# A change to a kernel

A Trainium2 kernel in raw Bass. Each change is traced through the code before it is run; then its result is given, and at the end why.

## The inputs

The reference program's inputs, by name, type and shape:

~~~text
x: float32 [2, 512, 128]
ctx_1024: float32 [2, 77, 128]
mask_Bx1xSxS2_if1: int32 [2, 1, 512, 77]
g_xattn: float32 [4]
g_ffn: float32 [4]
L0_xattn_Wq: float32 [128, 128]
L0_xattn_bq: float32 [128]
L0_xattn_Wo: float32 [128, 128]
L0_xattn_bo: float32 [128]
L0_ffn_w1: float32 [128, 512]
L0_ffn_b1: float32 [512]
L0_ffn_w2: float32 [512, 128]
L0_ffn_b2: float32 [128]
L1_xattn_Wq: float32 [128, 128]
L1_xattn_bq: float32 [128]
L1_xattn_Wk: float32 [128, 8]
L1_xattn_bk: float32 [8]
L1_xattn_Wv: float32 [128, 8]
L1_xattn_bv: float32 [8]
L1_xattn_Wo: float32 [128, 128]
L1_xattn_bo: float32 [128]
L1_ffn_gate_w: float32 [16, 128]
L1_ffn_w_gate_up: float32 [16, 128, 128]
L1_ffn_w_down: float32 [16, 64, 128]
L1_ffn_shared_w_gate: float32 [352, 128]
L1_ffn_shared_w_up: float32 [352, 128]
L1_ffn_shared_w_down: float32 [128, 352]
L1_ffn_shared_gate_w: float32 [1, 128]
L2_xattn_wq: float32 [128, 128]
L2_xattn_bq: float32 [128]
L2_xattn_wk: float32 [128, 128]
L2_xattn_bk: float32 [128]
L2_xattn_wv: float32 [128, 128]
L2_xattn_bv: float32 [128]
L2_xattn_wo: float32 [128, 128]
L2_xattn_bo: float32 [128]
L2_ffn_router_w: float32 [32, 128]
L2_ffn_router_b: float32 [32]
L2_ffn_weights1: float32 [32, 128, 32]
L2_ffn_bias1: float32 [32, 32]
L2_ffn_weights2: float32 [32, 32, 128]
L2_ffn_bias2: float32 [32, 128]
L3_xattn_Wq: float32 [128, 128]
L3_xattn_Wk: float32 [128, 128]
L3_xattn_Wv: float32 [128, 128]
L3_xattn_gru_wi: float32 [384, 128]
L3_xattn_gru_wh: float32 [384, 128]
L3_xattn_gru_bi: float32 [384]
L3_xattn_gru_bh: float32 [384]
L3_xattn_slot_norm_w: float32 [128]
L3_xattn_input_norm_w: float32 [128]
L3_ffn_rhs: float32 [128, 128]
~~~

## The kernel

This version passes the check below. Parts that the changes do not touch are left out, as marked.

~~~python
from contextlib import ExitStack
import numpy as np
import concourse.bass as bass
from concourse import mybir
ALU = mybir.AluOpType
ACT = mybir.ActivationFunctionType
AX = mybir.AxisListType
F32 = mybir.dt.float32
F32R = mybir.dt.float32r
BF16 = mybir.dt.bfloat16
I32 = mybir.dt.int32
P = 128
B = 2
S = 512
D = 128
T = S // P
CTX = 77
H = 16
DH = D // H
LANES = 4
# ... lines 21 to 27 left out
NJ = -(-GK // P)
GKP = NJ * P
BANKS = 8
# ... lines 31 to 33 left out
SHC = [(i, min(P, SH - i)) for i in range(0, SH, P)]
# ... lines 35 to 37 left out
ITERS = 3
MASKED = -(2.0 ** 100)
ROUND = 1.5 * 2.0 ** 23
LN_EPS, RMS_EPS = 1e-5, 1e-6
# ... lines 42 to 59 left out
    at, out = 0, {}
# ... lines 61 to 65 left out
LAG = 0
PREFER_STREAM = 0.0, 0.037, 0.293
# ... lines 68 to 74 stand in the diff
    def __init__(self, stream, phase, args, on, side, after, takes):
        self.stream, self.phase, self.args = stream, phase, args
        self.on, self.side, self.after, self.takes = on, side, after, list(takes.items())
        self.ends = []
def stream_steps(b):
    out = []
    def step(phase, *args, on=False, side=False, after=(), **takes):
        out.append(Step(b, phase, args, on, side, after, takes))
# ... lines 83 to 98 left out
    def norm(stage):
        step("norm", stage, dve=1.2, pool=1.2)
        step("norm_end", stage, dve=1.05 if stage < 7 else 3.6)
    def attention(stage, layer):
# ... lines 103 to 105 left out
        for t in range(T):
            step("maxima", layer, t, on=t < T - 1, pe=0.4 if layer else 0.9, dve=1.55,
                 after=[(PREPARATION, "keys_in", layer)] + ([] if layer else [(PREPARATION, "mask_parts")]))
# ... lines 109 to 111 left out
        for j in range(NJ):
            step("values", layer, j, on=j < NJ - 1, pe=1.75, **({"act": 1.2} if j == NJ - 1 else {}),
                 after=[(PREPARATION, "values_in", layer), (b, "scores", layer, j)])
# ... lines 115 to 146 left out
    for c in range(C2 + OPEN):
        if c < C2:
            step("hidden2", c, on=True, pe=0.86)
        if c == OPEN - 1:
            step("choice_turn", pe=0.43, act=0.5, dve=0.4, after=[(b, "router")])
        if c >= OPEN:
            step("choose", c - OPEN, on=True, pe=0.22, **{"act" if (c - OPEN) % 2 else "dve": 0.6})
# ... lines 154 to 174 stand in the diff
    return out
def schedule():
    streams = [stream_steps(b) for b in range(B + 1)]
    steps = {(st.stream, st.phase, *st.args): st for stream in streams for st in stream}
    orders = {"pe": [], "act": [], "dve": [], "pool": []}
    free = dict.fromkeys(orders, 0.0)
    banks = BankTurn()
    drained = {}
    done_at = [0.0, LAG, 0.0]
    def begin(st, earlier):
        engine = st.takes[len(st.ends)][0]
        if any(engine in [e for e, _ in other.takes[len(other.ends):]] for other in earlier):
# ... lines 187 to 206 left out
    while any(streams):
# ... lines 208 to 220 left out
        _, at, st = best
        engine, us = st.takes[len(st.ends)]
        if engine == "pe":
            banks.take(st.phase, units_of(st.phase, st.stream, st.args), st.stream, drained)
        free[engine] = at + us
        st.ends.append(at + us)
        for name, reader in finished_by(st.phase, st.stream, st.args):
            if reader == engine:
                drained[name] = at + us
        orders[engine].append((st.phase, st.stream, st.args))
        if len(st.ends) == len(st.takes):
            streams[st.stream].remove(st)
            if not st.side:
                done_at[st.stream] = max(done_at[st.stream], st.ends[0 if st.on else -1])
# ... lines 235 to 258 stand in the diff
def units_of(phase, b, args):
    if phase == "keys_in":
# ... lines 261 to 263 left out
    if phase == "masks":
        return [(("mask_t", i), "act") for i in range(B)]
# ... lines 266 to 272 stand in the diff
        return [(("max", args[0], b, args[1], g), "dve") for g in range(LANES)]
    if phase == "scores":
# ... lines 275 to 286 left out
        return [(("e_w", b, args[0]), "dve")]
    if phase == "down1":
# ... lines 289 to 322 stand in the diff
        self.psum, self.filled, self.drained = psum, filled, drained
        self.bank_of, self.before, self.filled_at, self.drained_at = {}, {}, {}, {}
        for phase, b, args in ORDERS["pe"]:
            for name, _ in units_of(phase, b, args):
# ... lines 327 to 329 left out
        for engine in ("act", "dve"):
            count = 0
            for phase, b, args in ORDERS[engine]:
                for name, reader in finished_by(phase, b, args):
                    if reader == engine:
                        count += 1
                        self.drained_at[name] = self.drained[reader], count
        assert self.filled_at.keys() == self.bank_of.keys() == self.drained_at.keys()
    def bank(self, *name):
        return self.psum[:, self.bank_of[name], :]
    def full(self, *name):
        return self.filled, self.filled_at[name]
    def emptied(self, *name):
        return self.drained_at[name]
    def reused(self, *name):
        return self.before[name] is not None
    def free(self, *name):
        return self.drained_at[self.before[name]]
def program(nc, a, out):
    with ExitStack() as ctx:
        def sb(name, shape, dt=F32):
            return ctx.enter_context(nc.sbuf_tensor(name, shape, dt))
        def sem(name):
            return ctx.enter_context(nc.semaphore(name))
# ... lines 354 to 366 left out
        def w(pack, name):
            lo, hi = columns(PACKS[pack])[0][name]
            return packs[pack][:, lo:hi]
        def col(name, i=0):
            lo = cols_at[name][0] + i
            return cols[:, lo:lo + 1]
# ... lines 373 to 382 left out
            lo, hi = halves_at[name]
            return halves[:, lo:hi]
# ... lines 385 to 391 stand in the diff
        gain = sb("gain", [P, 8])
        gbias = sb("gbias", [P, 4, D])
# ... lines 394 to 404 left out
        pn = sb("pn", [CTX, B, D])
        p_ss = sb("p_ss", [CTX, B])
# ... lines 407 to 416 stand in the diff
        rscale_b = sb("rscale_b", [P, D])
        stats = sb("stats", [P, B, T, 6])
        mv = sb("mv", [P, B, T, 2])
        nw = sb("nw", [P, B, 3, T])
        xn = sb("xn", [P, B, T, D])
        xn_t = sb("xn_t", [P, B, S])
# ... lines 423 to 425 left out
        q_t, q_u = q[:, :, 0, :], q[:, :, 1, :]
# ... lines 427 to 430 left out
        wide = sb("wide", [P, B, max(C1 + len(SHC), LANES * NJ), S])
# ... lines 432 to 435 left out
        route = sb("route", [P, B, 5, T, E2])
        route_s = sb("route_s", [P, B, 8, T])
# ... lines 438 to 452 stand in the diff
        filled = sem("bank_filled")
        drained = {"act": sem("bank_drained_by_act"), "dve": sem("bank_drained_by_dve")}
        consts_made = sem("consts_made")
        zeros_made = sem("zeros_made")
        dve_step = sem("dve_step")
# ... lines 458 to 463 stand in the diff
        keys_hi_ready = sem("keys_hi_ready")
        keys_lo_ready = sem("keys_lo_ready")
        mask_b_ready = sem("mask_b_ready")
        p_ss_ready = sem("p_ss_ready")
        pn_ready = sem("pn_ready")
        rq_ready = sem("rq_ready")
        def per_half(name):
            return [sem(f"{name}_{b}") for b in range(B)]
        var_ready = per_half("var_ready")
        xn_rstd_ready = per_half("xn_rstd_ready")
        xn_ready = per_half("xn_ready")
# ... lines 475 to 479 left out
        comb_ready = per_half("comb_ready")
        hot_ready = per_half("hot_ready")
        nothot_ready = per_half("nothot_ready")
# ... lines 483 to 491 stand in the diff
        stored = sem("stored")
        banks = Banks(psum, filled, drained)
        BIASED = {0: 0, 1: 1, 2: 2, 4: 3}
        GAIN_OF = [0, 4, 1, 5, 2, 6, 3, 7]
# ... lines 496 to 538 left out
        def _(pool):
            G = nc.gpsimd
            steps = [0]
            def link(ins):
                steps[0] += 1
                ins.then_inc(pool_step, 1)
                pool.wait_ge(pool_step, steps[0])
            def norm(b, stage):
# ... lines 547 to 550 left out
            def bias(b, stage):
                if stage == 0:
                    pool.wait_ge(*banks.emptied("obias", PREPARATION))
                pool.wait_ge(xn_ready[b], T * (stage + 1))
                G.tensor_tensor(x[:, b, :, :], x[:, b, :, :],
                                gbias[:, BIASED[stage]:BIASED[stage] + 1, :].broadcast_to([P, T, D]),
                                ALU.add).then_inc(bias_added[b], 1)
# ... lines 558 to 579 stand in the diff
        def _(pe):
            def start_unit(*name):
                if banks.reused(*name):
                    pe.wait_ge(*banks.free(*name))
                return banks.bank(*name)
            def mm(out_, lhs, rhs, start=True, stop=True, **kw):
                return nc.tensor.matmul(out_, lhs, rhs, start=start, stop=stop, **kw)
            def keep_warm(bk, phase):
                for _ in range(FILLERS.get(phase, 0)):
                    mm(bk, ident16, halves[:, 0:S])
            def keys_in(b, layer):
# ... lines 591 to 617 left out
            def slots_in(b, i):
# ... lines 619 to 624 left out
                elif i == 2:
                    pe.wait_ge(loaded["attn3"], 16)
                    pe.wait_ge(*banks.emptied("pn_t"))
                    for name, weights in (("kproj", "wk"), ("vproj", "wv")):
                        bk = start_unit(name)
                        mm(bk[:, 0:B * CTX], w("attn3", weights), pn_t[:, :]).then_inc(filled, 1)
                elif i == 3:
                    bk = start_unit("kq")
                    pe.wait_ge(*banks.emptied("kproj"))
# ... lines 634 to 647 stand in the diff
                    pe.wait_ge(loaded["consts"], 16)
                    pe.wait_ge(consts_made, 1)
                for t in range(T):
                    pe.wait_ge(xn_ready[b], T * stage + t + 1)
                    last = nc.tensor.transpose(bk[:, t * P:(t + 1) * P], (y if stage == 7 else xn)[:, b, t, :], ident)
                last.then_inc(filled, 1)
            def query(b, layer):
                bk = start_unit("q", layer, b)
                pe.wait_ge(*banks.emptied("xn_t", 2 * layer, b))
                mm(bk, w(f"attn{layer}", "wq")[:, 0:D], xn_t[:, b, :]).then_inc(filled, 1)
# ... lines 658 to 794 left out
            def router(b):
# ... lines 796 to 801 left out
            def choice_turn(b):
# ... lines 803 to 807 left out
            def hidden2(b, c):
                bk = start_unit("h2", b, c)
                if c == 0:
                    pe.wait_ge(loaded["ffn2"], 16)
                    pe.wait_ge(*banks.emptied("xn_t", 5, b))
                mm(bk, w("ffn2", "w1")[:, c * P:(c + 1) * P], xn_t[:, b, :], stop=False)
            def choose(b, c):
                if c == 0:
                    pe.wait_ge(nothot_ready[b], 1)
                mm(banks.bank("h2", b, c), sel2[:, c * P:(c + 1) * P], nothot_t[:, b, :], start=False).then_inc(filled, 1)
            def down2(b):
# ... lines 819 to 882 stand in the diff
                pe.wait_ge(*banks.emptied("rq_t"))
                pe.wait_ge(*banks.emptied("xn_t", 7, b))
# ... lines 885 to 887 left out
            mine = {"keys_in": keys_in, "values_in": values_in, "out_bias": out_bias, "masks": masks, "slots_in": slots_in,
                    "turn": turn, "query": query, "maxima": maxima, "max_rows": max_rows, "scores": scores, "values": values,
# ... lines 890 to 898 stand in the diff
        def _(act):
            A = nc.scalar
            steps = [0]
            def link(ins):
                steps[0] += 1
                ins.then_inc(act_step, 1)
                act.wait_ge(act_step, steps[0])
            def empty(dst, fn, name, rows_=P, cols_=512, **kw):
                act.wait_ge(*banks.full(*name))
                A.activation(dst, banks.bank(*name)[0:rows_, 0:cols_], fn, **kw).then_inc(drained["act"], 1)
            def keys_out(layer):
                act.wait_ge(*banks.full("k", layer))
                A.activation(k_t[:, layer, :, :].rearrange("p b k -> p (b k)"), banks.bank("k", layer)[:, 0:B * CTX],
                             ACT.Identity, bias=col(f"bk{layer}")).then_inc(drained["act"], 1)
            def round_(name, dst):
                lo, hi = rounded_at[name]
                A.activation(dst[:, :], rounded_in[:, lo:hi], ACT.Copy).then_inc(rounded_ready, 1)
            def keys_in(b, layer):
# ... lines 917 to 922 left out
            def out_bias(b):
                act.wait_ge(loaded["rows"], 16)
                A.activation(gain[:, :], row("g"), ACT.Tanh).then_inc(gain_ready, 1)
            def slots_in(b, i):
                if i == 0:
# ... lines 928 to 936 stand in the diff
                    last.then_inc(p_ss_ready, 1)
                elif i == 1:
# ... lines 939 to 953 stand in the diff
                 .then_inc(q_hi_ready[b], 1)
            def max_rows(b, layer):
                empty(mx_t[:, b, :], ACT.Copy, ("max_t", layer, b))
# ... lines 957 to 987 left out
            def choice_turn(b):
                empty(hot_t[:, b, :], ACT.Copy, ("hot_t", b), E2)
            def choose(b, c):
                if c % 2:
                    empty(wide[:, b, c, :], ACT.Relu, ("h2", b, c), bias=col("bias1", c))
            def down2(b):
# ... lines 994 to 1025 stand in the diff
        def _(dve):
            V = nc.vector
            steps = [0]
            def link(ins):
                steps[0] += 1
                ins.then_inc(dve_step, 1)
                dve.wait_ge(dve_step, steps[0])
            def norm(b, stage):
# ... lines 1034 to 1041 left out
            def norm_end(b, stage):
# ... lines 1043 to 1051 left out
                amax, scale, inverse = (route_s[:, b, i, :] for i in (2, 3, 4))
# ... lines 1053 to 1062 left out
            def flat(tile):
                return tile.rearrange("p t d -> p (t d)")
            def add_out(b, stage):
                dve.wait_ge(*banks.full("out", stage, b))
                if stage in BIASED:
                    dve.wait_ge(bias_added[b], BIASED[stage] + 1)
                g = GAIN_OF[stage]
                V.scalar_tensor_tensor(flat(x[:, b, :, :]), banks.bank("out", stage, b), gain[:, g:g + 1],
                                       flat(x[:, b, :, :]), ALU.mult, ALU.add).then_inc(drained["dve"], 1)
                dve.wait_ge(*banks.emptied("out", stage, b))
            def keys_in(b, layer):
# ... lines 1074 to 1135 left out
                    link(V.tensor_reduce(rscale[:, 0:1], w("attn3", "rhs_t"), AX.X, ALU.max, apply_absolute_value=True))
                    link(V.tensor_scalar(rscale[:, 1:2], rscale[:, 0:1], 1e-12, 1.0 / 127.0, ALU.max, ALU.mult))
                    link(V.reciprocal(rscale[:, 2:3], rscale[:, 1:2]))
                    link(V.tensor_scalar(rq[:, :], w("attn3", "rhs_t"), rscale[:, 2:3], ROUND, ALU.mult, ALU.add))
# ... lines 1140 to 1142 left out
                    V.tensor_scalar(kq[:, :], banks.bank("kq")[:, 0:B * CTX], col("w_slot"), D ** -0.5, ALU.mult,
                                    ALU.mult).then_inc(drained["dve"], 1)
                elif i == 4:
                    dve.wait_ge(*banks.full("rq_t"))
                    V.tensor_scalar(rhs_q[:, :], banks.bank("rq_t")[:, 0:D], -127.0, None, ALU.max)\
# ... lines 1148 to 1246 left out
            def router(b):
                rev = const("rev32").unsqueeze(1).broadcast_to([P, T, E2])
                dve.wait_ge(*banks.full("router", b))
                V.tensor_tensor(lg[:, b, :, :], banks.bank("router", b)[:, 0:T * E2].rearrange("p (t e) -> p t e", t=T),
                                row("router_b").unsqueeze(1).broadcast_to([P, T, E2]), ALU.add)\
                 .then_inc(drained["dve"], 1)
                dve.wait_ge(*banks.emptied("router", b))
                largest(b, lg[:, b, :, :], E2, route_s[:, b, 0, :], route[:, b, 3, :, :], rev)\
                    .then_inc(hot_ready[b], 1)
            def choice_turn(b):
                dve.wait_ge(zeros_made, 1)
                dve.wait_ge(*banks.emptied("hot_t", b))
                V.tensor_scalar(nothot_t[0:E2, b, :], hot_t[:, b, :], 1.0, -MASKED, ALU.subtract, ALU.mult)\
                 .then_inc(nothot_ready[b], 1)
            def choose(b, c):
                if c % 2 == 0:
# ... lines 1263 to 1311 stand in the diff
                    V.tensor_scalar(lhs_q[:, b, :], banks.bank("xn_t", 7, b), -127.0, None, ALU.max)\
                     .then_inc(drained["dve"], 1)
            def quantised(b):
                g = GAIN_OF[7]
                dve.wait_ge(*banks.emptied("rscale"))
                dve.wait_ge(*banks.full("out", 7, b))
# ... lines 1318 to 1320 left out
                last.then_inc(drained["dve"], 1)
                dve.wait_ge(*banks.emptied("out", 7, b))
                V.scalar_tensor_tensor(flat(x[:, b, :, :]), flat(xn[:, b, :, :]), gain[:, g:g + 1],
                                       flat(x[:, b, :, :]), ALU.mult, ALU.add).then_inc(x_final[b], 1)
            mine = {"norm": norm, "norm_end": norm_end, "keys_in": keys_in, "mask_parts": mask_parts, "values_in": values_in,
                    "out_bias": out_bias, "slots_in": slots_in, "query": query, "maxima": maxima, "sum_rows": sum_rows, "spread": spread,
# ... lines 1327 to 1334 stand in the diff
def _constants():
# ... lines 1336 to 1338 left out
    head, key = pair // CTX, pair % CTX
# ... lines 1340 to 1358 left out
def _side_by_side(m, n=P):
    k = -(-m.shape[0] // n)
    full = np.zeros((k * n,) + m.shape[1:], m.dtype)
# ... lines 1362 to 1366 left out
    filled = lambda m, n: np.concatenate([m, np.zeros(m.shape[:-1] + (n - m.shape[-1],), m.dtype)], -1)
# ... lines 1368 to 1412 left out
~~~

## The check

Each version is built for the chip and then run in the instruction-level simulator with its race detector on. The run must end, and the outputs must be finite and agree with the reference within bounds. A version can fail by a data race, a semaphore race, a deadlock, NaN or inf, wrong values, a read of memory that it has not written, or a refusal by the build. The simulator fills memory that was never written with NaN and refuses most reads of bytes that still belong to an earlier tile.

## Change 1, to the kernel above

~~~diff
--- before.py
+++ after.py
@@ -68,7 +68,9 @@
 PREFER_ENGINE = {"pe": 0.0, "act": -1.097, "dve": -0.1, "pool": -1.237}
 PER_STEP_LEFT = -0.001
 OPEN = 3
-FILLERS = {"slot_weights": 2, "gru": 3, "slots_back": 4, "quantised": 3}
+FILLERS = {"quantised": 3}
+KEYS = CTX + 1
+UPDATE = 3 * D + 2
 EARLY = 2
 PREPARATION = 2
 class Step:
@@ -154,21 +156,21 @@
     step("down2", pe=7.7, act=0.5)
     step("back", 5, pe=0.43, dve=0.7)
     norm(6)
-    step("turn", 6, pe=0.43, act=0.5)
+    step("slot_rows", side=True, pool=0.4, after=[(b, "down2")])
     for it in range(ITERS):
-        step("hidden_gate", it, "r", on=True, pe=0.86)
-        step("square", it, act=0.5, pe=0.85, dve=0.1, pool=1.0)
-        step("hidden_gate", it, "z", on=True, pe=0.86)
-        step("slot_products", it, on=True, pe=0.86, act=0.5)
-        step("slot_scores", it, pe=0.86, dve=1.3, act=0.8)
-        step("hidden_gate", it, "hn", on=True, pe=0.86, act=0.6)
-        step("slot_inverse", it, dve=0.1)
-        step("slot_sums", it, pe=0.75, dve=0.3)
-        step("slot_weights", it, pe=0.86, dve=0.6)
-        step("gru", it, on=True, pe=1.7, act=0.6, dve=1.25)
-        step("gru_z", it, on=True, pe=0.86, act=0.6, dve=1.0)
-        step("gru_end", it, act=0.6, dve=1.3, after=[(b, "gru", it), (b, "gru_z", it)])
-    step("slots_back", pe=0.43, dve=0.7)
+        step("square", it, side=True, act=1.25, pool=1.4)
+        step("slots_turn", it, pe=0.45, act=0.65)
+        step("slot_products", it, pe=0.55, dve=0.45, after=[(b, "square", it)])
+        step("slot_scores", it, on=True, pe=0.45, dve=0.65, act=0.75)
+        step("hidden", it, on=True, pe=2.65, act=1.25, dve=0.7)
+        step("slot_inverse", it, dve=0.75, after=[(b, "slot_scores", it)])
+        for t in range(T):
+            step("gru", it, t, on=t < T - 1, pe=0.68, dve=0.75,
+                 after=[(b, "hidden", it), (b, "slot_inverse", it)] + ([] if it else [(b, "slot_rows")]))
+        step("gru_r", it, on=True, act=0.65, dve=1.0)
+        step("gru_z", it, on=True, act=1.25, dve=0.5)
+        step("gru_end", it, act=0.65, dve=1.0, after=[(b, "gru_r", it), (b, "gru_z", it)])
+    step("slots_back", dve=0.7)
     norm(7)
     step("turn", 7, pe=0.86, dve=0.6)
     step("quantised", pe=0.2, dve=1.6)
@@ -235,24 +237,18 @@
     return orders, banks.dealt, max(free.values())
 class BankTurn:
     def __init__(self):
-        self.last_in, self.ring, self.dealt = {}, BANKS, {}
+        self.last_in, self.dealt = {}, {}
     def deal(self, phase, units, b, drained):
-        ring = BANKS // 2 if phase == "hidden_gate" else self.ring
         def since(bank):
             if bank is None:
                 return float("inf")
             return drained.get(self.last_in[bank], float("inf")) if bank in self.last_in else 0.0
-        free, dealt = sorted(range(ring), key=since) + [None], []
+        free, dealt = sorted(range(BANKS), key=since), []
         for name, _ in units:
-            if name[0] in ("r", "z"):
-                dealt.append((name, BANKS // 2 + 2 * b + (name[0] == "z")))
-            else:
-                dealt.append((name, free.pop(0) if free else None))
+            dealt.append((name, free.pop(0)))
         return dealt, max([since(bank) for _, bank in dealt], default=0.0)
     def take(self, phase, units, b, drained):
         dealt, _ = self.deal(phase, units, b, drained)
-        if phase == "hidden_gate":
-            self.ring = BANKS // 2
         for name, bank in dealt:
             self.dealt[name] = bank, self.last_in.get(bank)
             self.last_in[bank] = name
@@ -266,7 +262,7 @@
     if phase == "slots_in":
         return [[], [(("pn_t",), "act")], [(("kproj",), "act"), (("vproj",), "act")],
                 [(("kq",), "dve"), (("vw", 0), "act"), (("vw", 1), "act")],
-                [(("rq_t",), "dve"), (("rscale",), "act")]][args[0]]
+                [(("rq_t",), "dve"), (("rscale",), "act"), (("hb",), "act")]][args[0]]
     if phase == "turn":
         return [(("xn_t", args[0], b), "dve" if args[0] == 7 else "act")]
     if phase == "maxima":
@@ -289,34 +285,28 @@
         return [(("s_y", b), "act"), (("y", 3, b), "act")]
     if phase == "back":
         return ([(("s_out", b), "dve")] if args[0] == 3 else []) + [(("out", args[0], b), "dve")]
-    if phase == "hidden_gate":
-        return [((args[1], args[0], b), "act")]
-    if phase == "slot_products":
-        return [(("s", args[0], b), "act")]
-    if phase == "slot_scores":
-        return [(("rstd_b", args[0], b), "dve")]
+    if phase == "hidden":
+        return [((name, args[0], b), reader) for name, reader in (("hr", "act"), ("hz", "act"), ("hn", "dve"))]
     if phase == "gru":
-        return [(("n", args[0], b), "dve")]
+        return [(("u", args[0], b, args[1]), "dve")]
     one = {"query": ("q", "dve"), "max_rows": ("max_t", "act"), "sum_rows": ("sum_t", "dve"), "spread": ("inv", "dve"),
            "out_bias": ("obias", "dve"), "gates1": ("gates1", "dve"), "weights_turn": ("comb_t", "act"),
-           "router": ("router", "dve"), "choice_turn": ("hot_t", "act"), "square": ("ss", "dve"),
-           "slot_sums": ("asum", "dve"), "slot_weights": ("ra_b", "dve")}
+           "router": ("router", "dve"), "choice_turn": ("hot_t", "act"), "slots_turn": ("slots_t", "act"),
+           "slot_products": ("st", "dve"), "slot_scores": ("s", "act")}
     if phase in one:
         name, reader = one[phase]
         return [((name, *args[:1], b, *args[1:]), reader)]
     return {"project": [(("out", *args[:1], b), "dve")], "down0": [(("y", 1, b), "act")],
-            "down2": [(("y", 5, b), "act")], "slots_back": [(("out", 6, b), "dve")],
+            "down2": [(("y", 5, b), "act")],
             "quantised": [(("out", 7, b), "dve")]}.get(phase, [])
 def finished_by(phase, b, args):
-    if phase == "hidden2" or phase == "hidden_gate" and args[1] != "hn":
+    if phase == "hidden2":
         return []
     if phase == "values":
         return units_of(phase, b, (args[0], 0)) if args[1] == NJ - 1 else []
     if phase == "choose":
         return units_of("hidden2", b, args)
-    if phase == "gru_z":
-        return [(("z", args[0], b), "act")]
-    return ([(("r", args[0], b), "act")] if phase == "gru" else []) + units_of(phase, b, args)
+    return units_of(phase, b, args)
 ORDERS, DEALT, _ = schedule()
 class Banks:
     def __init__(self, psum, filled, drained):
@@ -385,7 +375,7 @@
         ident = const("ident")
         ident16, sel2 = half("ident16"), half("sel2")
         key_of = half("key_of")[0:CTX, :]
-        ones = sb("ones", [P, 2])
+        half_col = sb("half_col", [P, 1])
         sel1 = sb("sel1", [P, C1 * P], F32R)
         mask_b16 = sb("mask_b16", [P, B, T, CTX], BF16)
         mask_t = sb("mask_t", [CTX, B, S], BF16)
@@ -407,10 +397,11 @@
         p_small = sb("p_small", [CTX, 4, B])
         pn_t = sb("pn_t", [P, B * CTX])
         kproj = sb("kproj", [P, B * CTX])
-        vproj = sb("vproj", [P, B * CTX])
+        vproj = sb("vproj", [P, B, KEYS])
         kq = sb("kq", [P, B * CTX])
-        vw = sb("vw", [CTX, B, 3 * D])
-        half_bias = sb("half_bias", [P, 3])
+        vw = sb("vw", [P, B, UPDATE])
+        gate_bias = sb("gate_bias", [P, 2])
+        hidden_bias = sb("hidden_bias", [P, D])
         rscale = sb("rscale", [P, 4])
         rq = sb("rq", [P, D])
         rhs_q = sb("rhs_q", [P, D], BF16)
@@ -438,15 +429,21 @@
         comb = sb("comb", [P, B, T, 2 * E1], F32R)
         nothot_t = sb("nothot_t", [P, B, S], BF16)
         o_t, slots_t, y_t, s_y_t = q_t, q_t, q_t, xn_t
+        slots = xn
         pv_t, sum_t = q_u, xn_t
         lhs_q = nothot_t
         hot_t = xn[0:E2, :, :, :].rearrange("p b t d -> p b (t d)")
-        wide3 = wide[:, :, 0:11, :]
-        sq, ss, sc, ex, zs, an, tr, hnb, tz, tt, dd = [wide3[:, :, i, :] for i in range(11)]
-        nn = xn_t
+        gates_h = wide[:, :, 0:3, :].rearrange("p b i s -> p b (i s)").rearrange("p b (t e) -> p b t e", t=T)
+        gates = wide[:, :, 9:12, :].rearrange("p b i s -> p b (i s)").rearrange("p b (t e) -> p b t e", t=T)
+        ex, vw_s = wide[:, :, 3, :], wide[:, :, 4, 0:UPDATE]
+        products = wide[:, :, 5, 0:T * CTX].rearrange("p b (t k) -> p b t k", t=T)
+        def by_tile(tile):
+            return tile.rearrange("p b (t d) -> p b t d", t=T)
+        sq = by_tile(wide[:, :, 6, :])
+        tr, tz, nn, kept = by_tile(wide[:, :, 7, :]), by_tile(wide[:, :, 8, :]), by_tile(xn_t), by_tile(q_u)
         act_s = [q_t, q_u]
         y = wide[:, :, 0, :].rearrange("p b (t d) -> p b t d", t=T)
-        nmax = sb("nmax", [CTX, B, 4])
+        nmax = sb("nmax", [P, B, 4])
         psum = ctx.enter_context(nc.psum_tensor("psum", [P, BANKS, 512], F32))
         loaded = {k: sem("loaded_" + k) for k in
                   ["x_0", "x_1", "ctx_4", "bv", "cols", "rows", "consts", "rounded", "halves", "ctx_t", "ctx_rows", "mask"] + list(PACKS)}
@@ -458,6 +455,7 @@
         pool_step = sem("pool_step")
         act_step = sem("act_step")
         gain_ready = sem("gain_ready")
+        gate_bias_ready = sem("gate_bias_ready")
         rounded_ready = sem("rounded_ready")
         k_parts = sem("k_parts")
         minus_max_ready = sem("minus_max_ready")
@@ -483,9 +481,11 @@
         sq_ready = per_half("sq_ready")
         rstd_ready = per_half("rstd_ready")
         nmax_ready = per_half("nmax_ready")
-        ex_ready = per_half("ex_ready")
-        slot_inverse_ready = per_half("slot_inverse_ready")
-        ra_ready = per_half("ra_ready")
+        vw_ready = per_half("vw_ready")
+        slot_rows_ready = per_half("slot_rows_ready")
+        r_ready = per_half("r_ready")
+        n_in_ready = per_half("n_in_ready")
+        z_ready = per_half("z_ready")
         n_ready = per_half("n_ready")
         slots_ready = per_half("slots_ready")
         x_final = per_half("x_final")
@@ -558,22 +558,28 @@
             def keys_in(b, layer):
                 pool.wait_ge(k_parts, layer + 1)
                 spread_keys(G, layer, k_lo, keys_lo, keys_lo_ready)
+            def slot_rows(b):
+                pool.wait_ge(*banks.full("y", 5, b))
+                G.memset(ex[:, b, :], RMS_EPS).then_inc(slot_rows_ready[b], 1)
             def square(b, it):
-                pool.wait_ge(*banks.emptied("ss", it, b))
+                pool.wait_ge(sq_ready[b], it + 1)
+                link(G.tensor_scalar(nw[:, b, 0, :], nw[:, b, 1, :], 1.0 / D, RMS_EPS, ALU.mult, ALU.add))
                 G.tensor_tensor(nw[:, b, 2, :], nw[:, b, 0, :], minus_half[:, :], ALU.pow)\
                  .then_inc(rstd_ready[b], 1)
-            G.memset(ones[:, 0:1], 1.0)
-            G.memset(ones[:, 1:2], 1.0 / D)
+            G.memset(half_col[:, :], 0.5)
+            G.memset(nmax[:, :, 2:3], 1.0)
+            G.memset(vw[:, :, 3 * D:UPDATE], 1.0)
             G.memset(minus_half[:, :], -0.5)
             G.memset(keys_hi[:, :, :, GK:GKP].bitcast(F32), 0.0)
             G.memset(keys_lo[:, :, :, GK:GKP].bitcast(F32), 0.0)
             G.memset(minus_max[:, GK:GKP].bitcast(F32), 0.0)
+            G.memset(vproj[:, :, CTX:KEYS], 0.0)
             G.memset(ctx_4[:, :, GK:GKP], 0.0)
             G.memset(mx[:, :, :, :], 0.0).then_inc(consts_made, 1)
             G.memset(comb_t[:, :, :].bitcast(F32), 0.0)
             G.memset(nothot_t[:, :, :], 0.0).then_inc(zeros_made, 1)
             pool.wait_ge(consts_made, 1)
-            mine = {"norm": norm, "bias": bias, "keys_in": keys_in, "square": square}
+            mine = {"norm": norm, "bias": bias, "keys_in": keys_in, "square": square, "slot_rows": slot_rows}
             for phase, b, args in ORDERS["pool"]:
                 mine[phase](b, *args)
         @block.tensor
@@ -634,14 +640,21 @@
                     mm(bk[:, 0:B * CTX], w("attn3", "wq"), kproj[:, :]).then_inc(filled, 1)
                     for i in range(B):
                         bk = start_unit("vw", i)
+                        pe.wait_ge(gate_bias_ready, 1)
                         pe.wait_ge(*banks.emptied("vproj"))
-                        mm(bk[0:CTX, 0:3 * D], vproj[:, i * CTX:(i + 1) * CTX], w("attn3", "wi")).then_inc(filled, 1)
+                        mm(bk[0:KEYS, 0:3 * D], vproj[:, i, :], w("attn3", "wi"), stop=False)
+                        for g, bias in enumerate((gate_bias[:, 0:1], gate_bias[:, 1:2], col("bi", 2))):
+                            last = mm(bk[0:KEYS, g * D:(g + 1) * D], bias.broadcast_to([P, KEYS]), ident, start=False,
+                                      stop=g == 2)
+                        last.then_inc(filled, 1)
                 elif i == 4:
                     bk = start_unit("rq_t")
                     pe.wait_ge(rq_ready, 1)
                     nc.tensor.transpose(bk[:, 0:D], rq[:, :], ident).then_inc(filled, 1)
                     bk = start_unit("rscale")
                     mm(bk[:, 0:D], rscale[:, 1:2].broadcast_to([P, P]), ident).then_inc(filled, 1)
+                    bk = start_unit("hb")
+                    mm(bk[:, 0:D], col("bh", 2).broadcast_to([P, P]), ident).then_inc(filled, 1)
             def turn(b, stage):
                 bk = start_unit("xn_t", stage, b)
                 if stage == 0:
@@ -819,64 +832,45 @@
                 bk = start_unit("y", 5, b)
                 sum_chunks(bk, b, w("ffn2", "w2"), [(c, P) for c in range(C2)], "h2", stop=False)
                 mm(bk, w("ffn2", "bias2")[0:E2, :], hot_t[:, b, :], start=False).then_inc(filled, 1)
-            def square(b, it):
-                bk = start_unit("ss", it, b)
-                pe.wait_ge(sq_ready[b], it + 1)
-                for t in range(T):
-                    last = mm(bk[:, t:t + 1], sq[:, b, t * P:(t + 1) * P], ones[:, 1:2])
+            def slots_turn(b, it):
+                bk = start_unit("slots_t", it, b)
+                for t in range(T):
+                    if it == 0:
+                        pe.wait_ge(xn_ready[b], T * 6 + t + 1)
+                    elif t == 0:
+                        pe.wait_ge(slots_ready[b], it)
+                    last = nc.tensor.transpose(bk[:, t * P:(t + 1) * P], slots[:, b, t, :], ident)
                 last.then_inc(filled, 1)
-            def hidden_gate(b, it, name):
-                i = {"r": 0, "z": 1, "hn": 2}[name]
-                bk = start_unit(name, it, b)
-                if it == 0:
-                    pe.wait_ge(*banks.emptied("xn_t", 6, b))
-                else:
-                    pe.wait_ge(slots_ready[b], it)
-                last = mm(bk, w("attn3", "wh")[:, i * D:(i + 1) * D], slots_t[:, b, :], stop=name == "hn")
-                if name == "hn":
+            def hidden(b, it):
+                for i, name in enumerate(("hr", "hz", "hn")):
+                    bk = start_unit(name, it, b)
+                    if i == 0:
+                        pe.wait_ge(*banks.emptied("slots_t", it, b))
+                    for t in range(T):
+                        last = mm(bk[:, t * P:(t + 1) * P], slots_t[:, b, t * P:(t + 1) * P],
+                                  w("attn3", "wh")[:, i * D:(i + 1) * D])
                     last.then_inc(filled, 1)
             def slot_products(b, it):
-                bk = start_unit("s", it, b)
+                bk = start_unit("st", it, b)
                 if it == 0:
                     pe.wait_ge(*banks.emptied("kq"))
-                mm(bk[0:CTX, :], kq[:, b * CTX:(b + 1) * CTX], slots_t[:, b, :]).then_inc(filled, 1)
+                pe.wait_ge(*banks.emptied("slots_t", it, b))
+                for t in range(T):
+                    last = mm(bk[:, t * CTX:(t + 1) * CTX], slots_t[:, b, t * P:(t + 1) * P], kq[:, b * CTX:(b + 1) * CTX])
+                last.then_inc(filled, 1)
             def slot_scores(b, it):
-                bk = start_unit("rstd_b", it, b)
-                pe.wait_ge(rstd_ready[b], it + 1)
-                for t in range(T):
-                    last = mm(bk[0:CTX, t * P:(t + 1) * P], nw[:, b, 2, t:t + 1].broadcast_to([P, CTX]), ident)
+                bk = start_unit("s", it, b)
+                pe.wait_ge(*banks.emptied("st", it, b))
+                for t in range(T):
+                    last = nc.tensor.transpose(bk[0:CTX, t * P:(t + 1) * P], products[:, b, t, :], ident)
                 last.then_inc(filled, 1)
-            def slot_sums(b, it):
-                bk = start_unit("asum", it, b)
-                pe.wait_ge(slot_inverse_ready[b], it + 1)
-                for t in range(T):
-                    last = mm(bk[:, t:t + 1], ex[0:CTX, b, t * P:(t + 1) * P], nmax[:, b, 2:3])
-                last.then_inc(filled, 1)
-            def slot_weights(b, it):
-                bk = start_unit("ra_b", it, b)
-                keep_warm(bk, "slot_weights")
-                pe.wait_ge(ra_ready[b], it + 1)
-                for t in range(T):
-                    last = mm(bk[0:CTX, t * P:(t + 1) * P], route_s[:, b, 1, t:t + 1].broadcast_to([P, CTX]), ident)
-                last.then_inc(filled, 1)
-            def gru(b, it):
-                update = lambda i: (vw[:, b, i * D:(i + 1) * D], an[0:CTX, b, :])
-                if it == 0:
-                    pe.wait_ge(*banks.emptied("vw", B - 1))
-                bk = start_unit("n", it, b)
-                keep_warm(bk, "gru")
-                pe.wait_ge(*banks.emptied("ra_b", it, b))
-                mm(banks.bank("r", it, b), *update(0), start=False).then_inc(filled, 1)
-                mm(bk, *update(2)).then_inc(filled, 1)
-            def gru_z(b, it):
-                mm(banks.bank("z", it, b), vw[:, b, D:2 * D], an[0:CTX, b, :], start=False).then_inc(filled, 1)
-            def slots_back(b):
-                bk = start_unit("out", 6, b)
-                keep_warm(bk, "slots_back")
-                pe.wait_ge(slots_ready[b], ITERS)
-                for t in range(T):
-                    last = nc.tensor.transpose(bk[:, t * P:(t + 1) * P], slots_t[:, b, t * P:(t + 1) * P], ident)
-                last.then_inc(filled, 1)
+            def gru(b, it, t):
+                bk = start_unit("u", it, b, t)
+                if t == 0:
+                    if it == 0:
+                        pe.wait_ge(slot_rows_ready[b], 1)
+                    pe.wait_ge(vw_ready[b], it + 1)
+                mm(bk[:, 0:UPDATE], ex[0:KEYS, b, t * P:(t + 1) * P], vw_s[0:KEYS, b, :]).then_inc(filled, 1)
             def quantised(b):
                 bk = start_unit("out", 7, b)
                 keep_warm(bk, "quantised")
@@ -890,9 +884,8 @@
                     "sum_rows": sum_rows, "spread": spread, "project": project, "hidden0": hidden0, "down0": down0, "back": back,
                     "gates1": gates1, "shared": shared, "weights_turn": weights_turn, "experts": experts, "weigh": weigh,
                     "down1": down1, "router": router, "choice_turn": choice_turn, "hidden2": hidden2, "choose": choose,
-                    "down2": down2, "hidden_gate": hidden_gate, "slot_products": slot_products, "square": square,
-                    "slot_scores": slot_scores, "slot_sums": slot_sums,
-                    "slot_weights": slot_weights, "gru": gru, "gru_z": gru_z, "slots_back": slots_back, "quantised": quantised}
+                    "down2": down2, "slots_turn": slots_turn, "hidden": hidden, "slot_products": slot_products,
+                    "slot_scores": slot_scores, "gru": gru, "quantised": quantised}
             for phase, b, args in ORDERS["pe"]:
                 mine[phase](b, *args)
         @block.scalar
@@ -928,9 +921,8 @@
                     act.wait_ge(loaded["rounded"], 16)
                     round_("sel1", sel1)
                     for i in range(2):
-                        A.activation(half_bias[:, i:i + 1], col("bi", i), ACT.Identity, bias=col("bh", i))
-                    link(A.activation(half_bias[:, 2:3], col("bh", 2), ACT.Identity, scale=0.5))
-                    link(A.activation(half_bias[:, 0:2], half_bias[:, 0:2], ACT.Identity, scale=0.5))
+                        last = A.activation(gate_bias[:, i:i + 1], col("bi", i), ACT.Identity, bias=col("bh", i))
+                    last.then_inc(gate_bias_ready, 1)
                     act.wait_ge(loaded["ctx_rows"], 16)
                     for i in range(B):
                         last = A.activation(pn[:, i, :], ctx_rows[:, i, :], ACT.Square, accum_out=p_ss[:, i:i + 1])
@@ -939,15 +931,19 @@
                     empty(pn_t[:, :], ACT.Copy, ("pn_t",), cols_=B * CTX, scale=col("w_in"))
                 elif i == 2:
                     empty(kproj[:, :], ACT.Copy, ("kproj",), cols_=B * CTX)
-                    empty(vproj[:, :], ACT.Copy, ("vproj",), cols_=B * CTX)
+                    act.wait_ge(consts_made, 1)
+                    act.wait_ge(*banks.full("vproj"))
+                    A.activation(vproj[:, :, 0:CTX], banks.bank("vproj")[:, 0:B * CTX].rearrange("p (b k) -> p b k", b=B),
+                                 ACT.Copy).then_inc(drained["act"], 1)
                 elif i == 3:
                     for i in range(B):
-                        empty(vw[:, i, :], ACT.Copy, ("vw", i), CTX, 3 * D)
+                        empty(vw[0:KEYS, i, 0:3 * D], ACT.Copy, ("vw", i), KEYS, 3 * D)
                 else:
                     empty(rscale_b[:, :], ACT.Copy, ("rscale",), cols_=D)
+                    empty(hidden_bias[:, :], ACT.Copy, ("hb",), cols_=D, scale=0.5)
             def turn(b, stage):
                 if stage < 7:
-                    empty((slots_t if stage == 6 else xn_t)[:, b, :], ACT.Copy, ("xn_t", stage, b))
+                    empty(xn_t[:, b, :], ACT.Copy, ("xn_t", stage, b))
             def query(b, layer):
                 act.wait_ge(*banks.full("q", layer, b))
                 A.activation(q_hi[:, b, :], banks.bank("q", layer, b), ACT.Identity, bias=col(f"bq{layer}"))\
@@ -994,32 +990,43 @@
                 empty(y_t[:, b, :], ACT.Relu, ("y", 5, b))
             def square(b, it):
                 if it == 0:
-                    act.wait_ge(*banks.emptied("xn_t", 6, b))
+                    act.wait_ge(*banks.full("y", 5, b))
+                    act.wait_ge(xn_ready[b], T * 7)
                 else:
                     act.wait_ge(slots_ready[b], it)
-                A.activation(sq[:, b, :], slots_t[:, b, :], ACT.Square).then_inc(sq_ready[b], 1)
-            def slot_products(b, it):
-                empty(ss[0:CTX, b, :], ACT.Copy, ("s", it, b), CTX)
+                for t in range(T):
+                    last = A.activation(sq[:, b, t, :], slots[:, b, t, :], ACT.Square, accum_out=nw[:, b, 1, t:t + 1])
+                last.then_inc(sq_ready[b], 1)
+            def slots_turn(b, it):
+                empty(slots_t[:, b, :], ACT.Copy, ("slots_t", it, b))
             def slot_scores(b, it):
                 act.wait_ge(nmax_ready[b], it + 1)
-                A.activation(ex[0:CTX, b, :], sc[0:CTX, b, :], ACT.Exp, bias=nmax[:, b, 0:1],
-                             accum_out=nmax[:, b, 1:2]).then_inc(ex_ready[b], 1)
-            def hidden_gate(b, it, name):
-                if name == "hn":
-                    empty(hnb[:, b, :], ACT.Identity, ("hn", it, b), bias=half_bias[:, 2:3], scale=0.5)
-            def gru(b, it):
-                empty(tr[:, b, :], ACT.Tanh, ("r", it, b), bias=half_bias[:, 0:1], scale=0.5)
+                if it == 0:
+                    act.wait_ge(slot_rows_ready[b], 1)
+                A.activation(ex[0:CTX, b, :], banks.bank("s", it, b)[0:CTX, :], ACT.Exp, bias=nmax[0:CTX, b, 0:1],
+                             accum_out=nmax[0:CTX, b, 1:2]).then_inc(drained["act"], 1)
+            def hidden(b, it):
+                for i, name in enumerate(("hr", "hz")):
+                    act.wait_ge(*banks.full(name, it, b))
+                    A.activation(gates_h[:, b, :, i * D:(i + 1) * D],
+                                 banks.bank(name, it, b).rearrange("p (t d) -> p t d", t=T), ACT.Copy)\
+                     .then_inc(drained["act"], 1)
+            def gru_r(b, it):
+                act.wait_ge(*banks.emptied("u", it, b, T - 1))
+                A.activation(tr[:, b, :, :], gates[:, b, :, 0:D], ACT.Tanh, scale=0.5).then_inc(r_ready[b], 1)
             def gru_z(b, it):
-                empty(tz[:, b, :], ACT.Tanh, ("z", it, b), bias=half_bias[:, 1:2], scale=0.5)
+                link(A.activation(tz[:, b, :, :], gates[:, b, :, D:2 * D], ACT.Tanh, scale=0.5))
+                A.activation(tz[:, b, :, :], tz[:, b, :, :], ACT.Identity, bias=half_col[:, :], scale=0.5)\
+                 .then_inc(z_ready[b], 1)
             def gru_end(b, it):
-                act.wait_ge(*banks.emptied("n", it, b))
-                A.activation(nn[:, b, :], tt[:, b, :], ACT.Tanh, bias=col("bi", 2)).then_inc(n_ready[b], 1)
+                act.wait_ge(n_in_ready[b], it + 1)
+                A.activation(nn[:, b, :, :], tr[:, b, :, :], ACT.Tanh).then_inc(n_ready[b], 1)
             mine = {"keys_in": keys_in, "masks": masks, "out_bias": out_bias, "slots_in": slots_in, "turn": turn,
                     "query": query, "max_rows": max_rows, "scores": scores, "values": values,
                     "hidden0": hidden0, "down0": down0, "gates1": gates1, "shared": shared,
                     "weights_turn": weights_turn, "experts": experts, "down1": down1, "choice_turn": choice_turn,
-                    "choose": choose, "down2": down2, "square": square, "slot_scores": slot_scores, "gru": gru, "gru_z": gru_z,
-                    "hidden_gate": hidden_gate, "slot_products": slot_products, "gru_end": gru_end}
+                    "choose": choose, "down2": down2, "square": square, "slots_turn": slots_turn, "slot_scores": slot_scores,
+                    "hidden": hidden, "gru_r": gru_r, "gru_z": gru_z, "gru_end": gru_end}
             for phase, b, args in ORDERS["act"]:
                 mine[phase](b, *args)
         @block.vector
@@ -1263,49 +1270,55 @@
                     dve.wait_ge(*banks.full("h2", b, c))
                     V.tensor_scalar(wide[:, b, c, :], banks.bank("h2", b, c), col("bias1", c), 0.0, ALU.add, ALU.max)\
                      .then_inc(drained["dve"], 1)
-            def square(b, it):
-                dve.wait_ge(*banks.full("ss", it, b))
-                V.tensor_scalar(nw[:, b, 0, :], banks.bank("ss", it, b)[:, 0:T], RMS_EPS, None, ALU.add)\
+            def slot_products(b, it):
+                dve.wait_ge(*banks.full("st", it, b))
+                dve.wait_ge(rstd_ready[b], it + 1)
+                V.tensor_tensor(products[:, b, :, :],
+                                banks.bank("st", it, b)[:, 0:T * CTX].rearrange("p (t k) -> p t k", t=T),
+                                nw[:, b, 2, :].unsqueeze(2).broadcast_to([P, T, CTX]), ALU.mult).then_inc(drained["dve"], 1)
+            def slot_scores(b, it):
+                dve.wait_ge(*banks.full("s", it, b))
+                V.tensor_reduce(nmax[0:CTX, b, 0:1], banks.bank("s", it, b)[0:CTX, :], AX.X, ALU.max, negate=True)\
+                 .then_inc(nmax_ready[b], 1)
+            def hidden(b, it):
+                dve.wait_ge(*banks.full("hn", it, b))
+                V.scalar_tensor_tensor(gates_h[:, b, :, 2 * D:3 * D],
+                                       banks.bank("hn", it, b).rearrange("p (t d) -> p t d", t=T), 0.5,
+                                       hidden_bias[:, :].unsqueeze(1).broadcast_to([P, T, D]), ALU.mult, ALU.add)\
                  .then_inc(drained["dve"], 1)
-            def slot_scores(b, it):
-                dve.wait_ge(*banks.full("rstd_b", it, b))
+            def slot_inverse(b, it):
                 dve.wait_ge(*banks.emptied("s", it, b))
-                V.tensor_tensor(sc[0:CTX, b, :], ss[0:CTX, b, :], banks.bank("rstd_b", it, b)[0:CTX, :], ALU.mult)\
+                link(V.reciprocal(nmax[0:CTX, b, 2:3], nmax[0:CTX, b, 1:2]))
+                V.tensor_scalar(vw_s[0:KEYS, b, :], vw[0:KEYS, b, :], nmax[0:KEYS, b, 2:3], None, ALU.mult)\
+                 .then_inc(vw_ready[b], 1)
+            def gru(b, it, t):
+                u = banks.bank("u", it, b, t)
+                inverse = route_s[:, b, 1, t:t + 1]
+                if t == 0:
+                    dve.wait_ge(*banks.emptied("hz", it, b))
+                    dve.wait_ge(*banks.emptied("hn", it, b))
+                dve.wait_ge(*banks.full("u", it, b, t))
+                link(V.reciprocal(inverse, u[:, 3 * D:3 * D + 1]))
+                V.scalar_tensor_tensor(gates[:, b, t, :], u[:, 0:3 * D], inverse, gates_h[:, b, t, :], ALU.mult, ALU.add)\
                  .then_inc(drained["dve"], 1)
-                dve.wait_ge(*banks.emptied("rstd_b", it, b))
-                V.tensor_reduce(nmax[:, b, 0:1], sc[0:CTX, b, :], AX.X, ALU.max, negate=True)\
-                 .then_inc(nmax_ready[b], 1)
-            def slot_inverse(b, it):
-                dve.wait_ge(ex_ready[b], it + 1)
-                V.reciprocal(nmax[:, b, 2:3], nmax[:, b, 1:2]).then_inc(slot_inverse_ready[b], 1)
-            def slot_sums(b, it):
-                dve.wait_ge(*banks.full("asum", it, b))
-                V.tensor_scalar(route_s[:, b, 0, :], banks.bank("asum", it, b)[:, 0:T], RMS_EPS, None, ALU.add)\
-                 .then_inc(drained["dve"], 1)
-                dve.wait_ge(*banks.emptied("asum", it, b))
-                V.reciprocal(route_s[:, b, 1, :], route_s[:, b, 0, :]).then_inc(ra_ready[b], 1)
-            def slot_weights(b, it):
-                dve.wait_ge(*banks.full("ra_b", it, b))
-                V.scalar_tensor_tensor(an[0:CTX, b, :], ex[0:CTX, b, :], nmax[:, b, 2:3],
-                                       banks.bank("ra_b", it, b)[0:CTX, :], ALU.mult, ALU.mult)\
-                 .then_inc(drained["dve"], 1)
-            def gru(b, it):
-                dve.wait_ge(*banks.emptied("r", it, b))
-                link(V.scalar_tensor_tensor(tt[:, b, :], tr[:, b, :], 1.0, hnb[:, b, :], ALU.add, ALU.mult))
-                dve.wait_ge(*banks.full("n", it, b))
-                V.tensor_tensor(tt[:, b, :], tt[:, b, :], banks.bank("n", it, b), ALU.add)\
-                 .then_inc(drained["dve"], 1)
+            def gru_r(b, it):
+                dve.wait_ge(r_ready[b], it + 1)
+                link(V.tensor_tensor(tr[:, b, :, :], tr[:, b, :, :], gates_h[:, b, :, 2 * D:3 * D], ALU.mult))
+                V.tensor_tensor(tr[:, b, :, :], tr[:, b, :, :], gates[:, b, :, 2 * D:3 * D], ALU.add)\
+                 .then_inc(n_in_ready[b], 1)
             def gru_z(b, it):
-                dve.wait_ge(*banks.emptied("z", it, b))
-                link(V.tensor_scalar(zs[:, b, :], tz[:, b, :], 0.5, 0.5, ALU.mult, ALU.add))
-                link(V.tensor_tensor(zs[:, b, :], zs[:, b, :], slots_t[:, b, :], ALU.mult))
+                dve.wait_ge(z_ready[b], it + 1)
+                V.tensor_tensor(kept[:, b, :, :], tz[:, b, :, :], slots[:, b, :, :], ALU.mult)
             def gru_end(b, it):
                 dve.wait_ge(n_ready[b], it + 1)
-                link(V.scalar_tensor_tensor(dd[:, b, :], tz[:, b, :], 1.0, nn[:, b, :], ALU.subtract, ALU.mult))
-                V.scalar_tensor_tensor(slots_t[:, b, :], dd[:, b, :], -0.5, zs[:, b, :], ALU.mult, ALU.add)\
+                link(V.scalar_tensor_tensor(nn[:, b, :, :], tz[:, b, :, :], 1.0, nn[:, b, :, :], ALU.subtract, ALU.mult))
+                V.tensor_tensor(slots[:, b, :, :], kept[:, b, :, :], nn[:, b, :, :], ALU.subtract)\
                  .then_inc(slots_ready[b], 1)
             def slots_back(b):
-                add_out(b, 6)
+                dve.wait_ge(slots_ready[b], ITERS)
+                g = GAIN_OF[6]
+                link(V.scalar_tensor_tensor(flat(x[:, b, :, :]), flat(slots[:, b, :, :]), gain[:, g:g + 1],
+                                            flat(x[:, b, :, :]), ALU.mult, ALU.add))
             def turn(b, stage):
                 if stage == 7:
                     dve.wait_ge(*banks.full("xn_t", 7, b))
@@ -1327,8 +1340,9 @@
                     "project": project,
                     "hidden0": hidden0, "back": back, "gates1": gates1, "weights_turn": weights_turn,
                     "shared": shared, "experts": experts, "weigh": weigh, "router": router, "choice_turn": choice_turn,
-                    "choose": choose, "square": square, "slot_scores": slot_scores, "slot_inverse": slot_inverse, "slot_sums": slot_sums,
-                    "slot_weights": slot_weights, "gru": gru, "gru_z": gru_z, "gru_end": gru_end, "slots_back": slots_back,
+                    "choose": choose, "slot_products": slot_products, "slot_scores": slot_scores, "hidden": hidden,
+                    "slot_inverse": slot_inverse, "gru": gru, "gru_r": gru_r, "gru_z": gru_z, "gru_end": gru_end,
+                    "slots_back": slots_back,
                     "turn": turn, "quantised": quantised}
             for phase, b, args in ORDERS["dve"]:
                 mine[phase](b, *args)
~~~

### Trace

1. Hunks in diff order.
- FILLERS shrink; `KEYS` = 78 and `UPDATE` = 386 are new.
- The step list is rewritten: `slot_rows`, `square`, `slots_turn`, `slot_products`, `slot_scores`, `hidden`, `slot_inverse`, four `gru` steps, `gru_r`, `gru_z`, `gru_end`, `slots_back`.
- `BankTurn` deals all 8 banks and loses the ring.
- `units_of` gains `hb`, `hr`, `hz`, `u`, `slots_t`, `st`; `hn` and `s` move to the phases `hidden` and `slot_scores`.
- Buffers: `half_col`, `vproj` [P,B,78], `vw` [P,B,386], `gate_bias`, `hidden_bias`, `nmax` over P, `slots = xn`, new views of `wide`, `xn_t`, `q_u`.
- Semaphores: `gate_bias_ready`, `vw_ready`, `slot_rows_ready`, `r_ready`, `n_in_ready`, `z_ready` added; three pairs removed.
- Pool, PE, ACT and DVE bodies follow the new steps.

2. Arithmetic of `vw`. Row k gets `vproj[:, i, :]` times `wi`, then for g = 0, 1, 2 a matmul of `bias.broadcast_to([P, KEYS])` with `ident`, giving out[m,n] = bias[n]. The first matmul starts over columns 0:384 and partitions 0:78; the three others use `start=False` on subranges, so set bits make them add. Row 77 comes from `vproj` column 77, zeroed by `G.memset(vproj[:, :, CTX:KEYS], 0.0)`, and is bias alone. Columns 384 and 385 are 1.0 by memset.

3. Does the epsilon row distort the update? `ex` row 77 is RMS_EPS and `nmax` row 77 column 2 is 1.0. So u = sum a_k(v_k + bias) + EPS·bias, and u[384] = sum a_k + EPS. Dividing gives sum a_k v_k/(sum a_k + EPS) + bias, the old result with bias included.

4. Gate arithmetic. r and z biases are bi+bh, now unscaled, and Tanh has `scale=0.5`. `gates_h` third part is 0.5·hn + 0.5·bh (`hidden_bias` emptied with `scale=0.5`). `gates` third part is in + that, and `gru_r` adds tr times it: in + (1+tr)·0.5·h, as before. `tz` becomes z; `nn` = (z−1)n; `kept − nn` = z·h + (1−z)n. Correct. RMS: `1.0 / D` and `RMS_EPS` match the former `ones[:, 1:2]` and add.

5. Shapes. `wide[:, :, 9:12, :]` needs 12 chunks; GK's line is left out, but 12 chunks would follow from `LANES * NJ` with 4·77 = 308 keys per lane, NJ = 3. 3·512 = 1536 = 4·384, so `(t e)` divides. u uses 386·4 = 1544 bytes of a 2048-byte bank; `st` uses 308 columns. Views do not overlap: 0–2, 3, 4, 5, 6, 7, 8, 9–11.

6. First writes into `wide`, which holds the h2 chunks that down2 reads. Pool `slot_rows` waits `banks.full("y", 5, b)`; ACT `square` waits the same. `gates_h` writes wait on a fill later in PE order than y 5, and matmuls complete in program order. `products` and `vw_s` follow likewise. That suspicion fails.

7. `slots_t = q_t = y_t`: back 5 on PE reads `y_t`. ACT overwrites it only after `full("slots_t", 0, b)`, a later PE instruction. `nn` (xn_t) was read by hidden2 and router, earlier on PE. Closed.

8. `ex`: memset by Pool, then `act.wait_ge(slot_rows_ready[b], 1)` before Exp into 0:77. PE `gru` waits `slot_rows_ready` and `vw_ready`; `vw_ready` follows `emptied("s")`, hence Exp. Row 77 is written before its read.

9. Iteration it = 0, 1, 2 for `square`: ACT waits xn_ready T·7 = 28 or slots_ready 1, 2. Its increment brings sq_ready to 1, 2, 3; Pool waits it+1, links the first op, and raises rstd_ready. DVE `slot_products` waits it+1. `nw` columns: norm 6 readers are finished when xn_ready is 28. Overwriting `slots` in `gru_end` comes after rstd_ready, so after the ACT reads, and after the transposes, since everything depends on `full("slots_t")`.

10. PSUM bank `s` is read by DVE, then by ACT. ACT waits `nmax_ready[b], it + 1`, so there is no overlap; the bank is released by ACT's drained increment. Units, fills and drains: slots_in 4 fills rq_t, rscale, hb and ACT drains rscale, hb in the same order; hidden fills hr, hz, hn, with ACT draining two and DVE one. Each `u` is keyed (it, b, t) from args (it, t). Counts agree.

11. `kept` is written with no increment. Its reader in `gru_end` follows `link(V.scalar_tensor_tensor(nn...))`, a later DVE instruction whose completion is awaited. The Trainium skill calls the DVE queue strict FIFO and names a semaphore or one intervening DVE op as removing the stale read; both are present.

12. `tz` is rewritten in place on ACT after `link`. `gru_z` has no wait for `gates`, but follows `gru_r` on ACT, which waited for `emptied("u", it, b, T - 1)`; DVE's drains count in order, so all four tiles are done. At it = 1 DVE rewrites `gates` after z_ready 1 was met. `tr`: ACT writes, DVE rewrites after r_ready, ACT reads after n_in_ready.

13. `hidden_bias` and `vw` are read by DVE without a wait naming `hb` or `vw`. Does anything order them? `slot_inverse` waits `emptied("s")`, a count on the same ACT drain semaphore, covering every earlier ACT drain. For `hidden`, PE waited `emptied("slots_t")` before filling hn, and that count covers `hb` if slots_in 4 precedes slots_turn 0 on ACT. The placement lines of the schedule are left out. Preparation is a parallel stream with nothing shown to hold it back until the late slot phase, so the order is expected but not proved.

14. New PE reads of `col("bi", 2)` and `col("bh", 2)`: PE waits `gate_bias_ready`, raised by ACT after it read `cols` itself; thus the load is ordered. `half_col`, `nmax`, `vw` and `vproj` memsets precede `consts_made` on Pool; ACT waits it in slots_in 2. DVE's reads come long after, through ACT.

15. Deadlock. Pool's `slot_rows` precedes `square` of the same stream, which precedes `slot_products`; ACT's wait in slot_scores therefore looks backwards. The `after` lists cover rstd_ready, vw_ready and hidden. Every engine's `mine` has its phases; PE no longer has slots_back, whose step takes only DVE. Bank dealing needs at most three at once. No cycle appears.

16. Operands: DVE's PSUM ops take a single PSUM tensor; Pool touches only SBUF; transposes are fp32 to fp32. Growth is about 530 bytes per partition and five semaphores. Removed `ones` has no printed use left; unseen lines cannot be checked.

17. Weighing: no certain fault was found. The riskiest new access is the DVE read of `hidden_bias`, ordered through `pe.wait_ge(*banks.emptied("slots_t", it, b))` and the ACT drain count, given the preparation lands earlier. The version is expected to pass, with a small chance of a data race there.

Verdict before the run: it passes the check (chance of passing: 77 in 100).

### Result

The version passed the check. It also gave the right result on a Trainium2 chip.

## Why change 1 passed

A near version failed with a data race:

~~~text
RaceCondition: Serialization hazard (Pool instruction with Q7 core 4 writing SBUF partitions 64-79 then Pool instruction with Q7 core 0 writing SBUF partitions 64-79): the earlier instruction is Pool instruction #5 and engine Pool is only synchronized with Pool instructions through #4 when the current instruction issues; two Q7 cores both reading, or both writing, the same 16 SBUF partitions at the same time can corrupt data and hang the Pool engine (seen on trn2 hardware). Make the Pool engine wait for the earlier instruction's completion before it issues the current one.
Earlier instruction:
I-81 :  PL Memset out=[dt.float32@half_col_set:[[1, 128], [1, 1]]] mode=Const constant=1056964608 
[cut]
~~~

From that version to this one (the hunks that bear on the fault; 8 others are left out):

~~~diff
--- before.py
+++ after.py
@@ -560,5 +561,5 @@
             def slot_rows(b):
                 pool.wait_ge(*banks.full("y", 5, b))
-                G.memset(ex[64:96, b, :], RMS_EPS).then_inc(slot_rows_ready[b], 1)
+                G.memset(ex[:, b, :], RMS_EPS).then_inc(slot_rows_ready[b], 1)
             def square(b, it):
                 pool.wait_ge(sq_ready[b], it + 1)
@@ -567,5 +568,5 @@
                  .then_inc(rstd_ready[b], 1)
             G.memset(half_col[:, :], 0.5)
-            G.memset(nmax[64:96, :, 2:3], 1.0)
+            G.memset(nmax[:, :, 2:3], 1.0)
             G.memset(vw[:, :, 3 * D:UPDATE], 1.0)
             G.memset(minus_half[:, :], -0.5)
~~~

It holds most narrowly in Pool's constant fills. The passing lines are `G.memset(half_col[:, :], 0.5)` and then `G.memset(nmax[:, :, 2:3], 1.0)`. Both operands start at partition 0 and cover 128 partitions, so each Q7 core writes the same 16 partitions in both, and no wait is needed between them.

The near version had `G.memset(nmax[64:96, :, 2:3], 1.0)`. Cores are counted from the operand's start, so its core 0 owns 64-79, which core 4 could still be writing in `half_col`. The message names that `half_col` memset as the earlier instruction, and a later one with core 0 on 64-79. That later one is likely the `nmax` memset, since the text is cut.

The deciding rule comes from the message: two Q7 cores both reading, or both writing, the same 16 SBUF partitions need a completion wait or an explicit drain between the instructions. `G.memset(ex[64:96, b, :], RMS_EPS)` had the same shape, but no run shows it failing by itself.

Widening both fills costs no correctness. Rows 0:CTX of `nmax` column 2 are rewritten by the reciprocal before use, and row 77 keeps 1.0. The Exp overwrites `ex[0:CTX]` only after `act.wait_ge(slot_rows_ready[b], 1)`.

The trace in hindsight. The forecast was right, but no step tested the real risk. Step 14 only noted that the memsets "precede consts_made on Pool", and step 16 that "Pool touches only SBUF"; neither compared start partitions of neighbouring Pool operands. Step 8 did close the widened `ex` fill against the Exp.

One sentence of step 15 is false: "Bank dealing needs at most three at once". `maxima` deals one unit per `g in range(LANES)`, and `LANES = 4`, so the count is at least four; four is still within `BANKS = 8`.

Step 5 rested on the left-out GK line, and step 13 on left-out placement code. The pass settles step 13's doubt about `hidden_bias` for this built schedule: the race detector found nothing. Step 17 ranked that read riskiest and missed the Pool starts.

To carry over. When a change adds Pool memsets, compare the start partition of each with its unwaited Pool neighbours. A start of 64 after a full-height write puts two Q7 cores on the same 16 partitions.
